# A change to a kernel

A Trainium2 kernel in raw Bass. Each change is traced through the code before it is run; then its result is given, and at the end why.

## The inputs

From the reference program:

~~~python
kernel_name = 'mk_adj_preln_d4_adj_256_7150a2'
~~~

The reference program's inputs, by name, type and shape:

~~~text
x: float32 [32, 512, 256]
adj: int32 [512, 512]
L0_gnn_W: float32 [256, 256]
L0_gnn_a: float32 [4, 128]
L1_gnn_mlp1_w: float32 [256, 512]
L1_gnn_mlp1_b: float32 [512]
L1_gnn_mlp2_w: float32 [512, 256]
L1_gnn_mlp2_b: float32 [256]
L1_gnn_W_fc: float32 [512, 512]
L1_gnn_a_fc: float32 [1024, 1]
L1_gnn_W_hand: float32 [256, 256]
L1_gnn_a_hand: float32 [512, 1]
L2_gnn_W: float32 [256, 256]
L2_gnn_a: float32 [512, 1]
L3_gnn_W: float32 [256, 256]
L3_gnn_a: float32 [512, 1]
~~~

## The kernel

This version passes the check below. Parts that the changes do not touch are left out, as marked.

~~~python
from contextlib import ExitStack
import concourse.bass as bass
from concourse import mybir
ALU = mybir.AluOpType
ACT = mybir.ActivationFunctionType
F32 = mybir.dt.float32
F32R = mybir.dt.float32r
I32 = mybir.dt.int32
U8 = mybir.dt.uint8
AXX = mybir.AxisListType.X
B, N, F = 32, 512, 256
NBLK = 4
TINY = 1e-37
EPS = 1e-5
SHIFT = 30.0
LANES = 3
LANE_BANKS = {0: (0, 1, 2), 1: (3, 4), 2: (5, 6), 3: (5, 6, 7)}
XSLOTS = 4
class Queues:
    PARTS = ("pe", "dve", "act", "pool", "sp")
    def __init__(self, nc, ctx):
        self.nc, self.ctx = nc, ctx
        self.q, self.sems, self.count = {}, {}, {}
        self.lane = "I"
        self.pending = {}
        self.rank = 0
    def emit(self, part, fn, sig=None, ns=60, by=1):
        waits = self.pending.pop((self.lane, part), [])
        token = None
        if sig is not None:
            name = f"{part}_{self.lane}_{STAGE_OF.get(sig, sig)}"
            if name not in self.sems:
                self.sems[name] = self.ctx.enter_context(self.nc.semaphore(name))
                self.count[name] = 0
            self.count[name] += by
            token = (name, self.count[name])
        self.q.setdefault((self.lane, part), []).append((fn, waits, token, by, ns, self.rank))
        return token
    def wait(self, part, *tokens):
        self.pending.setdefault((self.lane, part), []).extend(tokens)
    def bursts(self):
        start = {}
        for lane in {lane for lane, _ in self.q}:
            at = {part: 0 for part in self.PARTS if (lane, part) in self.q}
            free, done = dict.fromkeys(at, 0.0), {}
            moved = True
            while moved:
                moved = False
                for part in at:
                    queue = self.q[(lane, part)]
                    while at[part] < len(queue):
                        _, waits, token, _, ns, _ = queue[at[part]]
                        own = [w for w in waits if w[0].split("_")[1] == lane]
                        if not all(w in done for w in own):
                            break
                        t = max([free[part]] + [done[w] + LAT[w[0].split("_")[0], part] for w in own])
                        start[(lane, part, at[part])] = t
                        free[part] = t + ns
                        if token is not None:
                            done[token] = free[part]
                        at[part] += 1
                        moved = True
        rest = {}
        for (lane, part), queue in self.q.items():
            left = 0.0
            for n in range(len(queue) - 1, -1, -1):
                key = (lane, part, n)
                if n + 1 < len(queue) and start[(lane, part, n + 1)] - start[key] - queue[n][4] > PAUSE:
                    left = 0.0
                left += queue[n][4]
                rest[key] = left
        return rest
    def merge(self):
        assert not any(self.pending.values())
        rest = self.bursts()
        at = {k: 0 for k in self.q}
        free = dict.fromkeys(self.PARTS, 0.0)
        done = {}
        ready = {}
        order = {p: [] for p in self.PARTS}
        left = sum(len(v) for v in self.q.values())
        while left:
            best = {}
            for (lane, part), n in at.items():
                queue = self.q[(lane, part)]
                if n == len(queue):
                    continue
                key = (lane, part, n)
                if key not in ready:
                    waits = queue[n][1]
                    if not all(w in done for w in waits):
                        continue
                    ready[key] = max([done[w] + LAT[w[0].split("_")[0], part] for w in waits], default=0.0)
                start = max(free[part], ready[key])
                rank = (start, 0 if part == "pool" else rest[key], queue[n][5])
                if part not in best or rank < best[part][0]:
                    best[part] = (rank, lane)
            assert best, "the lanes wait for each other"
            part = min(best, key=lambda p: best[p][0][0])
            (start, _, _), lane = best[part]
            item = self.q[(lane, part)][at[(lane, part)]]
            at[(lane, part)] += 1
            left -= 1
            free[part] = start + (50 if part == "sp" else item[4])
            if item[2] is not None:
                done[item[2]] = start + item[4]
            order[part].append(item)
        return order
    def play(self, part, order, eng):
        seen = {}
        for fn, waits, token, by, _, _ in order[part]:
            for name, value in waits:
                if seen.get(name, 0) < value:
                    seen[name] = value
                    eng.wait_ge(self.sems[name], value)
            ins = fn(eng)
            if token is not None:
                ins.then_inc(self.sems[token[0]], by)
        for name, value in self.pending.pop(("end", part), []):
            eng.wait_ge(self.sems[name], value)
PAUSE = 300
STAGE_OF = {sig: stage for stage, sigs in {
    "norm": ("st", "mv", "ve", "rs", "hn", "hT", "hThi", "hTlo"),
    "score": ("sc", "tm", "TM", "T", "u", "u1", "u2", "E"),
    "sums": ("hs", "S", "Sb"),
    "P": ("row", "P", "Phi", "Plo"),
    "hw": ("h", "raw", "hwf", "hwhi", "hwlo", "hwhi0", "hwlo0", "wch", "wcl"),
    "mlp": ("m1", "m2", "o1hi", "o1lo", "o3hi", "o3lo"),
    "att": ("att", "att0", "attf", "Df", "D", "rD", "rrow"),
    "post": ("yT", "yTT", "y0", "e0", "x0", "m0", "x0b", "yf", "ef", "mf", "ef2", "gf", "resf", "o2", "o2hi", "o2lo",
             "yh", "yh2", "eh", "mh", "eh2", "gh", "gh2", "xh", "r3", "e2", "g2", "x2", "y3", "y32", "x3"),
    "load": ("whi", "wlo", "wT", "wTe", "wA", "wAh", "wAl", "az"),
    "mask": ("mrow", "emp", "mT", "mTe", "emp2", "self", "mask"),
}.items() for sig in sigs}
LAT = {(a, b): {"pe": 200, "dve": 120, "act": 145, "pool": 115, "sp": 1500}[a] + {"pe": 80, "act": 10}.get(b, 0)
       for a in Queues.PARTS for b in Queues.PARTS}
LAT.update({(a, a): 60 for a in Queues.PARTS})
LAT["pool", "dve"] = 70
def build(nc, x_d, adj_d, L0_W, L0_a, m1_w, m1_b, m2_w, m2_b, fc_w, fc_a, ha_w, ha_a, L2_W, L2_a, L3_W, L3_a, out_d):
    ctx = ExitStack()
    with ctx:
        def sb(name, shape, dt=F32):
            return ctx.enter_context(nc.sbuf_tensor(name, shape, dt))
        L = Queues(nc, ctx)
        emit, wait = L.emit, L.wait
        bank = [ctx.enter_context(nc.psum_tensor(f"bank{i}", [128, 512], F32)) for i in range(8)]
        bank_free = [() for _ in range(8)]
        turn = {0: 0, 1: 0, 2: 0, 3: 0}
        identr = sb("identr", [128, 128], F32R)
        ident = identr[:, :].bitcast(F32)
        kshift = sb("kshift", [128, 1])
        minus1 = sb("minus1", [128, 1])
        mhalf = sb("mhalf", [128, NBLK])
        maskT = {k: sb(f"mask_{k}", [128, NBLK, N], U8) for k in ("ne", "gt", "self")}
        empty = {k: sb(f"empty_{k}", [128, NBLK]) for k in ("ne", "gt")}
        b1 = sb("b1", [128, 4])
        b2 = sb("b2", [128, 2])
        def weights(name, kb, fo, nq):
            return {"hi": sb(name + "_hi", [128, kb, fo + nq], F32R),
                    "lo": sb(name + "_lo", [128, kb, fo + nq], F32R), "kb": kb, "fo": fo, "nq": nq}
        W0 = weights("w0", 2, 256, 8)
        WM1 = weights("wm1", 2, 512, 0)
        WFC = weights("wfc", 4, 512, 2)
        WM2 = weights("wm2", 4, 256, 0)
        WHA = weights("wha", 2, 256, 2)
        W2 = weights("w2", 2, 256, 2)
        W3 = weights("w3", 2, 256, 2)
        PARTS2 = ("hi", "lo")
        xs = [sb(f"x{i}", [128, NBLK, F]) for i in range(XSLOTS)]
        raw = [sb(f"raw{s}", [128, NBLK, 264]) for s in range(LANES)]
        X = [[raw[s][:, :, :].rearrange("p b n -> p (b n)")[:, 0:1024].rearrange("p (a n) -> p a n", a=2),
              sb(f"X{s}", [128, 2, 512])[:, :, :]] for s in range(LANES)]
        P = [{p: sb(f"P{s}{p}", [128, NBLK, N], F32R) for p in PARTS2} for s in range(LANES)]
        hT = [{p: P[s][p][:, 0:2, :] for p in PARTS2} for s in range(LANES)]
        oT = {p: sb(f"oT{p}", [128, 4, N], F32R) for p in PARTS2}
        rT = {p: sb(f"rT{p}", [128, 2, N], F32R) for p in PARTS2}
        hws = [{p: sb(f"hw{s}{p}", [128, NBLK, 264], F32R) for p in PARTS2} for s in range(LANES)]
        wdf = [{p: sb(f"wdf{s}{p}", [128, NBLK], F32R) for p in PARTS2} for s in range(LANES)]
        rowt = [sb(f"rowt{s}", [128, N]) for s in range(LANES)]
        NH = 4
        sm = [{
            "st": sb(f"st{s}", [128, NBLK, 6]), "mv": sb(f"mv{s}", [128, NBLK, 2]),
            "ve": sb(f"ve{s}", [128, NBLK]), "rs": sb(f"rs{s}", [128, NBLK]),
            "tm": sb(f"tm{s}", [128, NH]),
            "T": sb(f"T{s}", [128, NH]), "A": sb(f"A{s}", [128, 3, NH, NBLK]),
            "E": sb(f"E{s}", [128, 3, NH, NBLK]),
            "D": sb(f"D{s}", [128, NH, NBLK]), "rD": sb(f"rD{s}", [128, NH, NBLK]),
            "hs": sb(f"hs{s}", [128, 2]), "hsr": sb(f"hsr{s}", [128, 2, 2], F32R),
            "Sb": sb(f"Sb{s}", [128, F]),
        } for s in range(LANES)]
        P_free = [[()] * NBLK for _ in range(LANES)]
        raw_free = [()] * LANES
        st_free_of = [[(), ()] for _ in range(LANES)]
        hw_free = [()] * LANES
        rowt_free = [()] * LANES
        oT_free = ()
        rT_free = ()
        x_free = [()] * XSLOTS
        def take_bank(s):
            ring = LANE_BANKS[s]
            i = ring[turn[s] % len(ring)]
            turn[s] += 1
            assert bank_free[i] is not None
            wait("pe", *bank_free[i])
            bank_free[i] = None
            return i
        def f32(ap):
            return ap.bitcast(F32)
        def d_ns(n, psum=False):
            return (130 if psum else 65) + 1.04 * n
        def a_ns(n, ptr=0):
            return (144 if ptr else 52 if n < 280 else 94) + 0.83 * n
        def p_ns(n):
            return 60 + 2.2 * n
        TR_NS = 107
        L.lane, L.rank = "I", -1
        id_st = X[2][1][:, 0, 0:128]
        t0 = emit("pool", lambda e: e.memset(id_st, 0.0), "c0")
        wait("pool", t0)
        t0 = emit("pool", lambda e: e.affine_select(out=id_st, in_=id_st, compare_op=ALU.not_equal,
                                                      fill=1.0, base=0, pattern=[[-1, 128]],
                                                      channel_multiplier=1), "id")
        emit("pool", lambda e: e.memset(kshift[:, :], SHIFT))
        emit("pool", lambda e: e.memset(minus1[:, :], -1.0))
        t_const = emit("pool", lambda e: e.memset(mhalf[:, :], -0.5), "const")
        wait("dve", t0)
        t_id = emit("dve", lambda e: e.tensor_copy(identr[:, :], id_st), "idr")
        x_v = x_d.rearrange("n (p b) f -> n p b f", b=NBLK)
        o_v = out_d.rearrange("n (p b) f -> n p b f", b=NBLK)
        t_x = {}
        def load_x(b):
            wait("sp", *x_free[b % XSLOTS])
            t_x[b] = emit("sp", lambda e: e.dma_start(xs[b % XSLOTS][:, :, :], x_v[b]), f"xin{b % XSLOTS}",
                          ns=3000, by=16)
        load_x(0)
        wT = X[1][0]
        a_st = X[1][1][:, 0, 0:32].rearrange("p (k q) -> p k q", q=8)
        st_free = [[], [t_id]]
        misc = {"wT": (), "a": ()}
        def load_weights(w, w_d, a_fill):
            kb, fo, nq = w["kb"], w["fo"], w["nq"]
            wv = w_d.rearrange("(k p) n -> p k n", p=128)
            per = 1024 // fo
            tiles, toks, n_c = [], [], (kb + per - 1) // per
            for c in range(n_c):
                k0, k1 = c * per, min(kb, (c + 1) * per)
                dst = X[2][c].rearrange("p a n -> p (a n)")[:, 0:(k1 - k0) * fo].rearrange(
                    "p (k n) -> p k n", n=fo)
                wait("sp", *st_free[c])
                toks.append(emit("sp", lambda e, dst=dst, k0=k0, k1=k1: e.dma_start(dst, wv[:, k0:k1, :]),
                                 f"wl{c}", ns=3500, by=16))
                tiles += [dst[:, k, :] for k in range(k1 - k0)]
            ta_ = None
            if nq:
                wait("dve", *misc["a"])
                tz = emit("dve", lambda e: e.memset(a_st, 0.0), "az")
                wait("sp", tz)
                ta_ = a_fill()
            wait("act", *toks)
            for k in range(kb):
                th = emit("act", lambda e, k=k: e.copy(w["hi"][:, k, 0:fo], tiles[k]), "whi", ns=a_ns(fo))
            wait("dve", *toks, th)
            for k in range(kb):
                tl = emit("dve", lambda e, k=k: e.tensor_tensor(w["lo"][:, k, 0:fo], tiles[k], f32(w["hi"][:, k, 0:fo]),
                                                                ALU.subtract), "wlo", ns=d_ns(fo))
            free = [tl]
            if nq:
                ob = fo // 128
                wait("pe", *toks, ta_, t_id)
                for k in range(kb):
                    bk = take_bank(3)
                    for o in range(ob):
                        tw = emit("pe", lambda e, k=k, o=o, bk=bk: e.transpose(
                            bank[bk][:, o * 128:(o + 1) * 128], tiles[k][:, o * 128:(o + 1) * 128],
                            ident[:, :]), "wT", ns=TR_NS)
                    wait("dve", tw, *misc["wT"])
                    te = emit("dve", lambda e, bk=bk, ob=ob: e.tensor_copy(
                        wT[:, 0, 0:ob * 128], bank[bk][:, 0:ob * 128]), "wTe", ns=d_ns(ob * 128))
                    bank_free[bk] = (te,)
                    wait("pe", te)
                    bk = take_bank(3)
                    for o in range(ob):
                        tp = emit("pe", lambda e, o=o, bk=bk, ob=ob: e.matmul(
                            bank[bk][:, 0:nq], wT[:, 0, o * 128:(o + 1) * 128], a_st[:, o, 0:nq],
                            start=(o == 0), stop=(o == ob - 1)), "wA")
                    misc["wT"] = misc["a"] = (tp,)
                    wait("dve", tp)
                    te = emit("dve", lambda e, k=k, bk=bk: e.tensor_copy(w["hi"][:, k, fo:fo + nq], bank[bk][:, 0:nq]),
                              "wAh")
                    wait("dve", te)
                    te = emit("dve", lambda e, k=k, bk=bk: e.tensor_tensor(
                        w["lo"][:, k, fo:fo + nq], bank[bk][:, 0:nq], f32(w["hi"][:, k, fo:fo + nq]),
                        ALU.subtract), "wAl")
                    bank_free[bk] = (te,)
                free.append(tw)
            for c in range(n_c):
                st_free[c] = free
            return [tl] + ([te] if nq else [])
        def a_dma(dst, src):
            return emit("sp", lambda e: e.dma_start(dst, src, allow_slow_non_contiguous=True), "al", ns=2500, by=16)
        def fill_heads():
            for h in range(4):
                for t in range(2):
                    p0 = (h % 2) * 64
                    tok = a_dma(a_st[p0:p0 + 64, h // 2, t * 4 + h:t * 4 + h + 1],
                                L0_a[h, t * 64:(t + 1) * 64].rearrange("(p o) -> p o", o=1))
            return tok
        def fill_col(a_d, ob):
            def go():
                for t in range(2):
                    tok = a_dma(a_st[:, 0:ob, t],
                                a_d[t * ob * 128:(t + 1) * ob * 128, 0].rearrange("(k p) -> p k", p=128))
                return tok
            return go
        t_w = {}
        t_w["L0"] = load_weights(W0, L0_W, fill_heads)
        adj_v = adj_d.rearrange("(p b) j -> p b j", b=NBLK)
        wait("dve", *misc["wT"], *misc["a"])
        t_pe, t_red = (), ()
        for half in range(2):
# ... lines 321 to 326 left out
            for k, op in (("ne", ALU.not_equal), ("gt", ALU.is_gt)):
                t_m = emit("dve", lambda e, k=k, op=op, src=src, mrow=mrow: e.tensor_scalar(
                    mrow[k][:, :, :], src, 0.0, None, op), "mrow", ns=d_ns(1024))
            st_free[half] = [t_m]
            wait("dve", t_m)
# ... lines 332 to 361 left out
        t_bias = emit("sp", lambda e: e.dma_start(b1[:, :], m1_b.rearrange("(k p) -> p k", p=128),
                                                  allow_slow_non_contiguous=True), "b", ns=2500, by=16)
        t_bias = emit("sp", lambda e: e.dma_start(b2[:, :], m2_b.rearrange("(k p) -> p k", p=128),
                                                  allow_slow_non_contiguous=True), "b", ns=2500, by=16)
        t_w["m1"] = load_weights(WM1, m1_w, None)
        t_w["fc"] = load_weights(WFC, fc_w, fill_col(fc_a, 4))
        t_w["m2"] = load_weights(WM2, m2_w, None)
        t_w["ha"] = load_weights(WHA, ha_w, fill_col(ha_a, 2))
        t_w["L2"] = load_weights(W2, L2_W, fill_col(L2_a, 2))
        t_w["L3"] = load_weights(W3, L3_W, fill_col(L3_a, 2))
        ended = tuple(st_free[0]) + tuple(st_free[1]) + misc["wT"]
        for s_ in (1, 2):
            raw_free[s_] = ended
            st_free_of[s_] = [ended, ended]
        def mm3(out, a, b, first, last, sig=None, group=True, n=512):
            t = None
            for q, (u, v) in enumerate(((a[0], b[0]), (a[0], b[1]), (a[1], b[0]))):
                st, sp = first and q == 0, last and q == 2
                t = emit("pe", lambda e, u=u, v=v, st=st, sp=sp: e.matmul(
                    out, u, v, start=st, stop=sp, skip_group_check=not group),
                    sig if (sp and sig) else None, ns=max(107, n / 2.4)) or t
            return t
        def block_stats(s, x, b, t_in):
            m = sm[s]
            wait("dve", *t_in)
            t = emit("dve", lambda e: e.bn_stats(m["st"][:, b, :], x[:, b, :]), "st", ns=335)
            wait("dve", t)
            return emit("dve", lambda e: e.bn_aggr(m["mv"][:, b, :], m["st"][:, b, :]), "mv", ns=75)
        def layer_norm(s, x, t_mv):
            t = rstd(s, t_mv)
            return normalize(s, x, t)
        def rstd(s, t_mv):
            m = sm[s]
            wait("dve", t_mv)
            t = emit("dve", lambda e: e.tensor_scalar(m["ve"][:, :], m["mv"][:, :, 1], EPS, None, ALU.add), "ve")
            wait("pool", t, t_const)
            t = emit("pool", lambda e: e.tensor_tensor(m["rs"][:, :], m["ve"][:, :], mhalf[:, :], ALU.pow), "rs",
                     ns=960)
            return t
# ... lines 401 to 428 left out
        def scores(s, t_raw, alpha, nh):
# ... lines 430 to 436 left out
            for h in range(nh):
                t = emit("pe", lambda e, h=h: e.transpose(
                    bank[bm][:, h * 128:(h + 1) * 128], m["tm"][:, h:h + 1].broadcast_to([128, 128]),
                    ident[:, :]), "TM", ns=TR_NS)
            wait("dve", t)
# ... lines 442 to 445 left out
            wait("dve", t)
            Tb = m["T"][:, 0:nh].rearrange("p (h o) -> p h o", o=1).broadcast_to([128, nh, NBLK])
            t = emit("dve", lambda e: e.tensor_tensor(m["A"][:, 2, 0:nh, :], sc[:, 0:nh, :], Tb, ALU.add), "u")
            t_u = emit("dve", lambda e: e.tensor_tensor(m["A"][:, 0, 0:nh, :], sc[:, nh:2 * nh, :], Tb,
                                                        ALU.subtract), "u1")
            wait("dve", t)
            t = emit("dve", lambda e: e.tensor_scalar(m["A"][:, 2, 0:nh, :], m["A"][:, 2, 0:nh, :],
                                                      0.0, None, ALU.max), "u2")
            wait("act", t, t_const)
            for q, src, sc_ in ((2, 2, -(1.0 - alpha)), (1, 0, 1.0 - alpha), (0, 0, alpha)):
# ... lines 456 to 463 left out
        def row_of(s, src, t_src):
            wait("pe", t_src)
            bk = take_bank(s)
            for b in range(NBLK):
                t = emit("pe", lambda e, b=b: e.transpose(
                    bank[bk][:, b * 128:(b + 1) * 128], src[:, b:b + 1].broadcast_to([128, 128]),
                    ident[:, :]), "row", ns=TR_NS)
            return bk, t
        def build_P(s, h, mask, t_E, row):
            m = sm[s]
            bk, t_row = row
            rowv = bank[bk][:, :]
            if mask is None:
                wait("act", t_row, *rowt_free[s])
                t_row = emit("act", lambda e: e.copy(rowt[s][:, :], bank[bk][:, :]), "row", ns=478)
# ... lines 479 to 481 left out
            for j in range(NBLK):
                st = X[s][1][:, j % 2, :]
                wait("dve", t_row, t_E, *st_free_of[s][j % 2])
                r = m["E"][:, 1, h, j:j + 1]
                if mask is None:
                    t = emit("dve", lambda e, r=r, st=st: e.tensor_scalar(
                        st, rowv, r, None, ALU.max), "P", ns=340)
                    rowt_free[s] = (t,)
                else:
# ... lines 491 to 498 left out
                out.append(tl)
            if mask is not None:
                bank_free[bk] = (t,)
            return out
        def project_raw(s, src, w, t_src, f0):
# ... lines 504 to 516 left out
            return t, tp
        def scale_split(s, t_E, hw, free):
            m = sm[s]
            for b in range(NBLK):
                wj = m["E"][:, 0, 0, b:b + 1]
                wait("act", t_E, *free)
                t = emit("act", lambda e, b=b, wj=wj: e.activation(
                    hw["hi"][:, b, 0:256], raw[s][:, b, 0:256], ACT.Copy, scale=wj), "hwhi", ns=400)
                wait("dve", t, *free)
                t = emit("dve", lambda e, b=b, wj=wj: e.scalar_tensor_tensor(
                    hw["lo"][:, b, 0:256], raw[s][:, b, 0:256], wj, f32(hw["hi"][:, b, 0:256]),
                    ALU.mult, ALU.subtract), "hwlo", ns=396)
            raw_free[s] = (t,)
            return t
        def project_scaled(s, src, w, t_E, hw, free, fs):
            m, kb = sm[s], w["kb"]
            for b in range(NBLK):
# ... lines 534 to 538 left out
                wj = m["E"][:, 0, 0, b:b + 1]
                wait("act", tp, t_E, *free)
                t = emit("act", lambda e, b=b, bk=bk, wj=wj: e.activation(
                    hw["hi"][:, b, 0:256], bank[bk][:, 0:256], ACT.Copy, scale=wj), "hwhi", ns=358)
                wait("dve", t, t_E, *free)
                t = emit("dve", lambda e, b=b, bk=bk, wj=wj: e.scalar_tensor_tensor(
                    hw["lo"][:, b, 0:256], bank[bk][:, 0:256], wj, f32(hw["hi"][:, b, 0:256]),
                    ALU.mult, ALU.subtract), "hwlo", ns=396)
                bank_free[bk] = (t,)
            return t, tp
        def weight_columns(src, hi, lo, t_E, free):
            wait("dve", t_E, *free)
            t = emit("dve", lambda e: e.tensor_copy(hi, src), "wch")
            wait("dve", t)
            return emit("dve", lambda e: e.tensor_tensor(lo, src, f32(hi), ALU.subtract), "wcl")
        def column_sums(s, w, t_hs):
# ... lines 555 to 562 left out
            for k in range(2):
                a = tuple(m["hsr"][:, k, p:p + 1].broadcast_to([128, 128]) for p in range(2))
                t = mm3(bank[bk][:, 0:256], a, (w["hi"][:, k, 0:256], w["lo"][:, k, 0:256]), k == 0, k == 1, "S", n=256)
            wait("act", t)
# ... lines 567 to 570 left out
        def gat256(s, src, w, t_src, alpha, mask, evacuate):
# ... lines 572 to 577 left out
            t_P = build_P(s, 0, mask, t_E, row)
            hw, free = hws[s], hw_free[s]
            wc = m["E"][:, 0, 0, :].rearrange("p (b o) -> p b o", o=1).broadcast_to([128, NBLK, 2])
            t_c = weight_columns(wc, hw["hi"][:, :, 256:258], hw["lo"][:, :, 256:258], t_E, free)
            t_h = scale_split(s, t_E, hw, free)
            wait("pe", t_h, t_c)
            for i in range(NBLK):
# ... lines 585 to 591 left out
                td = emit("dve", lambda e, bk=bk, i=i: e.tensor_scalar(
                    m["D"][:, 0, i:i + 1], bank[bk][:, 256:257], TINY, None, ALU.max), "D", ns=66)
                wait("dve", td)
                td = emit("dve", lambda e, i=i: e.reciprocal(m["rD"][:, 0, i:i + 1], m["D"][:, 0, i:i + 1]), "rD",
# ... lines 596 to 599 left out
        def blocks(tile):
            return tile.rearrange("p a (b n) -> p (a b) n", n=256)
        t_layer = {}
        def layer0(b):
# ... lines 604 to 609 left out
            t_c0, t_E = scores(s, t_raw, 0.2, 4)
            hw, free = hws[s], hw_free[s]
            hv = {p: hw[p][:, :, :].rearrange("p b (h n) -> p b h n", n=66) for p in PARTS2}
            row = row_of(s, m["E"][:, 2, 0, :], t_c0)
            rv = raw[s][:, :, 0:256].rearrange("p b (h n) -> p b h n", n=64)
            wait("dve", t_E)
            for bl in range(NBLK):
                wb = m["E"][:, 0, :, bl:bl + 1].broadcast_to([128, 4, 64])
                t = emit("dve", lambda e, bl=bl, wb=wb: e.tensor_tensor(rv[:, bl], rv[:, bl], wb, ALU.mult), "hwf",
                         ns=d_ns(256))
            for bp in range(2):
                bs = slice(2 * bp, 2 * bp + 2)
                wait("act", t, *free)
                for bl in (2 * bp, 2 * bp + 1):
                    t1 = emit("act", lambda e, bl=bl: e.copy(hv["hi"][:, bl, :, 0:64], rv[:, bl]), "hwhi0", ns=307)
                wait("pool", t1, *free)
                for bl in (2 * bp, 2 * bp + 1):
                    t_hw = emit("pool", lambda e, bl=bl: e.tensor_tensor(
# ... lines 628 to 631 left out
            t_P = build_P(s, 0, maskT["ne"], t_E, row)
            wc = m["E"][:, 0, :, :].rearrange("p h (b o) -> p b h o", o=1).broadcast_to([128, NBLK, 4, 2])
            t_c = weight_columns(wc, hv["hi"][:, :, :, 64:66], hv["lo"][:, :, :, 64:66], t_E, free)
            wait("pe", t_hw, t_c)
            y_free = raw_free[s]
            for h in range(4):
# ... lines 638 to 659 left out
                wait("dve", t)
                t = emit("dve", lambda e, ov=ov, h=h: e.tensor_scalar(m["D"][:, h, :], ov[:, :, 64], TINY, None,
                                                                      ALU.max), "D", ns=66)
                wait("dve", t)
                t = emit("dve", lambda e, h=h: e.reciprocal(m["rD"][:, h, :], m["D"][:, h, :]), "rD", ns=70)
                rb = m["rD"][:, h, :].rearrange("p (i o) -> p i o", o=1).broadcast_to([128, NBLK, 64])
                y = X[s][0][:, h % 2, 0:256].rearrange("p (i n) -> p i n", n=64)
                ex = X[s][0][:, h % 2, 256:512].rearrange("p (i n) -> p i n", n=64)
# ... lines 668 to 687 left out
        def layer1a(b):
# ... lines 689 to 697 left out
            for fo in range(4):
                bk = take_bank(s)
                cols = slice(fo * 128, (fo + 1) * 128)
                for k in range(2):
                    wait("pe", t_h[k])
                    tp = mm3(bank[bk][:, :], (WM1["hi"][:, k, cols], WM1["lo"][:, k, cols]),
                             (hT[s]["hi"][:, k, :], hT[s]["lo"][:, k, :]), k == 0, k == 1, "m1")
                st = X[s][fo // 2][:, fo % 2, :]
# ... lines 706 to 723 left out
            row = row_of(s, m["E"][:, 2, 0, :], t_c0)
            t_P = build_P(s, 0, None, t_E, row)
            hw = hws[s]
            t_c = weight_columns(m["E"][:, 0, 0, :], wdf[s]["hi"][:, :], wdf[s]["lo"][:, :], t_E, hw_free[s])
            t_hw = scale_split(s, t_E, hw, hw_free[s])
            def attend_f(fo):
                bk = take_bank(s)
                fc = slice((fo % 2) * 128, (fo % 2 + 1) * 128)
                for j in range(NBLK):
                    tt = mm3(bank[bk][:, :], (hw["hi"][:, j, fc], hw["lo"][:, j, fc]),
                             (P[s]["hi"][:, j, :], P[s]["lo"][:, j, :]), j == 0, j == NBLK - 1, "attf")
                return bk, tt
            def post_y(fo, f):
                bk, t_at = f
                q = fo % 2
                wait("dve", t_at, t_rr, *raw_free[s])
                ty = emit("dve", lambda e: e.tensor_tensor(ta[:, q, :], bank[bk][:, :], rrow[:, :], ALU.mult),
                          "yf", ns=602)
                bank_free[bk] = (ty,)
                wait("act", ty, *st_free_of[s][q])
                te = emit("act", lambda e: e.activation(tb[:, q, :], ta[:, q, :], ACT.Exp), "ef", ns=520)
                return ty, te
            def post_pair(fos, t_e, t_proj):
                pair = [(n, fo, ta[:, fo % 2, :], tb[:, fo % 2, :]) for n, fo in enumerate(fos)]
                t, tr = [None, None], [None, None]
                for n, fo, y, ex in pair:
                    wait("dve", t_e[n])
                    t[n] = emit("dve", lambda e, ex=ex: e.tensor_scalar(ex, ex, 1.0, None, ALU.min), "mf",
                                ns=d_ns(256))
                for n, fo, y, ex in pair:
# ... lines 754 to 767 left out
                td = t[1]
                t_o2 = [None, None]
                for n, fo, y, ex in pair:
                    wait("act", t[n], t_proj)
# ... lines 772 to 782 left out
            for j in range(NBLK):
                wait("pe", t_P[j])
                t = mm3(bank[bk][:, :], tuple(wdf[s][p][:, j:j + 1].broadcast_to([128, 128]) for p in PARTS2),
                        (P[s]["hi"][:, j, :], P[s]["lo"][:, j, :]), j == 0, j == NBLK - 1, "Df")
            rrow = rowt[s]
# ... lines 788 to 815 left out
        def layer1b(b):
            nonlocal oT_free, rT_free
            s, x, o = b % LANES, xs[b % XSLOTS], oT
            m = sm[s]
            ta, tb = X[s]
            tA, tB = blocks(ta), blocks(tb)
            wait("pe", *t_w["m2"])
            wait("act", t_bias)
            bks = [take_bank(s), take_bank(s)]
            for fo, k in ((0, 2), (0, 3), (1, 2), (1, 3), (0, 0), (1, 0), (0, 1), (1, 1)):
                cols = slice(fo * 128, (fo + 1) * 128)
                wait("pe", t_layer["1a", b][k])
                t_m = mm3(bank[bks[fo]][:, :], (WM2["hi"][:, k, cols], WM2["lo"][:, k, cols]),
                          (o["hi"][:, k, :], o["lo"][:, k, :]), k == 2, k == 1, "m2")
                if k == 1:
                    bks[fo] = (bks[fo], t_m)
            oT_free = (t_m,)
            t_os = []
            for fo, (bk, tp) in enumerate(bks):
                wait("act", tp, *raw_free[s])
                t = emit("act", lambda e, bk=bk, fo=fo: e.activation(
                    ta[:, fo, :], bank[bk][:, :], ACT.Relu, bias=b2[:, fo:fo + 1]), "m2", ns=571)
                bank_free[bk] = (t,)
                wait("act", t, *rT_free)
                t_hs = emit("act", lambda e, fo=fo: e.activation(
                    rT["hi"][:, fo, :], ta[:, fo, :], ACT.Copy, accum_out=m["hs"][:, fo:fo + 1]), "o3hi",
                    ns=571)
                eng = ("pool", "dve")[fo]
                wait(eng, t_hs, *rT_free)
                t_o = emit(eng, lambda e, fo=fo: e.tensor_tensor(
                    rT["lo"][:, fo, :], ta[:, fo, :], f32(rT["hi"][:, fo, :]), ALU.subtract), "o3lo",
                    ns=(1225, 602)[fo])
                t_os.append(t_o)
            raw_free[s] = tuple(t_os)
            t_S = column_sums(s, WHA, t_hs)
            def turn_back(bp):
                bk = take_bank(s)
                for bb in range(2):
                    for k in range(2):
                        out = bank[bk][:, bb * 256 + k * 128:bb * 256 + (k + 1) * 128]
                        cols = slice((2 * bp + bb) * 128, (2 * bp + bb + 1) * 128)
                        for p in PARTS2:
                            tr = emit("pe", lambda e, out=out, k=k, cols=cols, p=p,
                                      st=(bb == 0 and k == 0 and p == "hi"):
                                      e.matmul(out, rT[p][:, k, cols], identr[:, :], start=st,
                                               stop=(p == "lo"), skip_group_check=True),
                                      "r3" if (bb, k, p) == (1, 1, "lo") else None, ns=54)
                return bk, tr
            wait("pe", *t_os)
            bk, tr = turn_back(0)
            wait("act", tr, *rowt_free[s])
            t_row = emit("act", lambda e, bk=bk: e.copy(rowt[s][:, :], bank[bk][:, :]), "r3", ns=520)
            bank_free[bk] = (t_row,)
            ends, r3, t_y, t_x2 = {}, {}, {}, {}
            def start(i, bk, td):
                wait("act", td, *raw_free[s])
                t_y[i] = emit("act", lambda e: e.activation(
                    tA[:, i, :], bank[bk][:, 0:256], ACT.Copy, scale=m["rD"][:, 0, i:i + 1]), "yh", ns=400)
                t_bk = t_y[i]
                third(i - 2)
                second(i - 1)
                first(i)
                return (t_bk,)
            def first(i):
                wait("dve", t_y[i], t_S)
                t = emit("dve", lambda e: e.scalar_tensor_tensor(
                    tA[:, i, :], m["Sb"][:, :], empty["gt"][:, i:i + 1], tA[:, i, :], ALU.mult, ALU.add), "yh2",
                    ns=396)
                wait("act", t, *st_free_of[s][0], *st_free_of[s][1])
                t_y[i] = emit("act", lambda e: e.activation(tB[:, i, :], tA[:, i, :], ACT.Exp), "eh", ns=307)
            def second(i):
                if i < 0:
                    return
                wait("dve", t_y[i])
                t = emit("dve", lambda e: e.tensor_scalar(tB[:, i, :], tB[:, i, :], 1.0, None, ALU.min), "mh",
                         ns=200)
                wait("act", t)
                t_y[i] = emit("act", lambda e: e.activation(tB[:, i, :], tB[:, i, :], ACT.Exp,
                                                            bias=minus1[:, 0:1]), "eh2", ns=400)
                if i < 2:
                    r3v, t3 = rowt[s][:, i * 256:(i + 1) * 256], t_row
                else:
                    if 1 not in r3:
                        r3[1] = turn_back(1)
                    bk, t3 = r3[1]
                    r3v = bank[bk][:, (i - 2) * 256:(i - 1) * 256]
                wait("dve", t3)
                ends[i] = emit("dve", lambda e: e.scalar_tensor_tensor(
                    tA[:, i, :], tA[:, i, :], 0.0, r3v, ALU.max, ALU.add), "gh", ns=335)
                if i == 3:
                    bank_free[bk] = (ends[i],)
            def third(i):
                if i < 0:
                    return
                xb = x[:, i, :]
                wait("dve", ends[i], t_y[i])
                t = emit("dve", lambda e: e.scalar_tensor_tensor(
                    tA[:, i, :], tB[:, i, :], -1.0, tA[:, i, :], ALU.add, ALU.add), "gh2", ns=335)
                wait("dve", t)
                t = emit("dve", lambda e: e.scalar_tensor_tensor(
                    xb, tA[:, i, :], 0.0, xb, ALU.max, ALU.add), "xh", ns=335)
                t_x2[i] = t
                ends[i] = block_stats(s, x, i, (t,))
            wait("pe", *t_w["ha"])
            gat256(s, rT, WHA, (t_os[0], t_os[1]), 0.2, maskT["gt"], start)
            third(2)
            second(3)
            third(3)
            rT_free = (r3[1][1],)
            rowt_free[s] = (t_x2[1],)
            raw_free[s] = (t_x2[3],)
            st_free_of[s] = [(t_x2[3],), (t_x2[3],)]
            t_layer["1b", b] = ends[3]
        def layer2(b):
            s, x = b % LANES, xs[b % XSLOTS]
            m = sm[s]
            ta, tb = X[s]
            tA, tB = blocks(ta), blocks(tb)
            t_h = layer_norm(s, x, t_layer["1b", b])
            t_e, t_x2, ends = {}, {}, {}
            def start(i, bk, td):
                wait("act", td, *raw_free[s], *st_free_of[s][0], *st_free_of[s][1])
                emit("act", lambda e: e.activation(
                    tA[:, i, :], bank[bk][:, 0:256], ACT.Relu, scale=m["rD"][:, 0, i:i + 1]), "rl2", ns=358)
                t_e[i] = emit("act", lambda e: e.activation(
                    tB[:, i, :], bank[bk][:, 0:256], ACT.Exp, scale=m["rD"][:, 0, i:i + 1]), "e2", ns=358)
                if i:
                    finish(i - 1)
                return (t_e[i],)
            def finish(i):
                xb = x[:, i, :]
                wait("dve", t_e[i])
                t = emit("dve", lambda e: e.scalar_tensor_tensor(
                    tA[:, i, :], tB[:, i, :], 1.0, tA[:, i, :], ALU.min, ALU.add), "g2", ns=335)
                wait("dve", t)
                t_x2[i] = emit("dve", lambda e: e.scalar_tensor_tensor(
                    xb, tA[:, i, :], -1.0, xb, ALU.add, ALU.add), "x2", ns=335)
                ends[i] = block_stats(s, x, i, (t_x2[i],))
            wait("pe", *t_w["L2"])
            gat256(s, hT[s], W2, t_h, 0.2, maskT["self"], start)
            finish(3)
            raw_free[s] = (t_x2[3],)
            st_free_of[s] = [(t_x2[3],), (t_x2[3],)]
            t_layer[2, b] = ends[3]
        t_store = {}
        def layer3(b):
            s, x = b % LANES, xs[b % XSLOTS]
            m = sm[s]
            tA = blocks(X[s][0])
            t_h = layer_norm(s, x, t_layer[2, b])
            t_S = column_sums(s, W3, t_h[1])
            if b + LANES < B:
                entry(b + LANES)
            t_y = {}
            def start(i, bk, td):
                wait("act", td, *raw_free[s])
                t_y[i] = emit("act", lambda e: e.activation(
                    tA[:, i, :], bank[bk][:, 0:256], ACT.Copy, scale=m["rD"][:, 0, i:i + 1]), "y3", ns=400)
                if i:
                    finish(i - 1)
                return (t_y[i],)
            def finish(i):
                xb = x[:, i, :]
                wait("dve", t_y[i], t_S)
                t = emit("dve", lambda e: e.scalar_tensor_tensor(
                    tA[:, i, :], m["Sb"][:, :], empty["ne"][:, i:i + 1], tA[:, i, :], ALU.mult, ALU.add), "y32",
                    ns=396)
                wait("dve", t)
                t_y[i] = emit("dve", lambda e: e.scalar_tensor_tensor(
                    xb, tA[:, i, :], 0.0, xb, ALU.max, ALU.add), "x3", ns=335)
            wait("pe", *t_w["L3"])
            gat256(s, hT[s], W3, t_h, 0.01, maskT["ne"], start)
            finish(3)
            raw_free[s] = (t_y[3],)
            wait("sp", t_y[3])
            t_store[b] = emit("sp", lambda e: e.dma_start(o_v[b], x[:, :, :]), f"out{b % XSLOTS}", ns=3000, by=16)
            x_free[b % XSLOTS] = (t_store[b],)
        def entry(b):
            s, x = b % LANES, xs[b % XSLOTS]
            for bl in range(NBLK):
                t = block_stats(s, x, bl, (t_x[b],))
            t_layer["rs", b] = rstd(s, t)
        def load(b):
            if b < B:
                L.lane, L.rank = "X", b
                load_x(b)
        for b in range(1, LANES):
            load(b)
        for b in range(B):
            load(b + LANES)
            L.lane, L.rank = f"L{b % LANES}", b
            if b < LANES:
                entry(b)
            for stage in (layer0, layer1a, layer1b, layer2, layer3):
                stage(b)
        for b in range(max(0, B - XSLOTS), B):
            L.pending.setdefault(("end", "sp"), []).append(t_store[b])
        ends = L.pending.pop(("end", "sp"))
        order = L.merge()
        L.pending[("end", "sp")] = ends
        block = ctx.enter_context(nc.Block())
        @block.sync
        def _(e):
            L.play("sp", order, e)
        @block.tensor
        def _(e):
            L.play("pe", order, e)
        @block.vector
        def _(e):
            L.play("dve", order, e)
        @block.scalar
        def _(e):
            L.play("act", order, e)
        @block.gpsimd
        def _(e):
            L.play("pool", order, e)
_INS = ["x", "adj", "L0_gnn_W", "L0_gnn_a", "L1_gnn_mlp1_w", "L1_gnn_mlp1_b", "L1_gnn_mlp2_w", "L1_gnn_mlp2_b",
        "L1_gnn_W_fc", "L1_gnn_a_fc", "L1_gnn_W_hand", "L1_gnn_a_hand", "L2_gnn_W", "L2_gnn_a", "L3_gnn_W",
        "L3_gnn_a"]
def kernel(**inputs):
    import numpy as _np
    import concourse.bacc as _bacc
    from concourse import mybir as _mybir
    from concourse.bass_utils import run_bass_kernel_spmd as _run
    nc = _bacc.Bacc("TRN2", target_bir_lowering=False, num_devices=1)
    arrays, args = {}, []
    for name in _INS:
        a = _np.ascontiguousarray(inputs[name])
        arrays[f"in_{name}_dram"] = a
        args.append(nc.dram_tensor(f"in_{name}_dram", a.shape, _mybir.dt.from_np(a.dtype), kind="ExternalInput").ap())
    args.append(nc.dram_tensor("out_0_dram", (B, N, F), F32, kind="ExternalOutput").ap())
    build(nc, *args)
    r = _run(nc, [arrays], core_ids=[0])
    return r.results[0]["out_0_dram"]
~~~

## The check

Each version is built for the chip and then run in the instruction-level simulator with its race detector on. The run must end, and the outputs must be finite and agree with the reference within bounds. A version can fail by a data race, a semaphore race, a deadlock, NaN or inf, wrong values, a read of memory that it has not written, or a refusal by the build. The simulator fills memory that was never written with NaN and refuses most reads of bytes that still belong to an earlier tile. The race detector takes semaphore waits and drains, with what follows from them, as order. Queue order serves between TensorE's matmuls and transposes, except in the row-tile case below; on another engine it does not order a compute instruction's write after an earlier compute instruction's read, whatever the distance. It also counts as data races, when nothing orders them, two engines on one PSUM bank and 32-partition quadrant, reads included; two matmuls from different row tiles of one tiling mode into one bank and quadrant; and two Pool instructions in which different Q7 cores both read or both write the same 16 partitions, the cores being counted from each operand's start partition. A wait on an engine's compute instruction covers its earlier compute instructions. Most reads of SBUF or PSUM bytes last written under another tensor's name are refused, padding included.

## Change 1, to the kernel above

~~~diff
--- before.py
+++ after.py
@@ -14,7 +14,7 @@
 EPS = 1e-5
 SHIFT = 30.0
 LANES = 3
-LANE_BANKS = {0: (0, 1, 2), 1: (3, 4), 2: (5, 6), 3: (5, 6, 7)}
+LANE_BANKS = {0: (0, 1, 2), 1: (3, 4), 2: (5, 6), 3: (5, 6)}
 XSLOTS = 4
 class Queues:
     PARTS = ("pe", "dve", "act", "pool", "sp")
@@ -101,6 +101,8 @@
             item = self.q[(lane, part)][at[(lane, part)]]
             at[(lane, part)] += 1
             left -= 1
+            if part == "pe" and free[part] and start - free[part] > IDLE:
+                order[part] += [(self.idle, (), None, 0, 213, 0)] * int((start - free[part]) * FILL / 213)
             free[part] = start + (50 if part == "sp" else item[4])
             if item[2] is not None:
                 done[item[2]] = start + item[4]
@@ -119,6 +121,7 @@
         for name, value in self.pending.pop(("end", part), []):
             eng.wait_ge(self.sems[name], value)
 PAUSE = 300
+IDLE, FILL = 700, 0.8
 STAGE_OF = {sig: stage for stage, sigs in {
     "norm": ("st", "mv", "ve", "rs", "hn", "hT", "hThi", "hTlo"),
     "score": ("sc", "tm", "TM", "T", "u", "u1", "u2", "E"),
@@ -1011,6 +1014,8 @@
         for b in range(max(0, B - XSLOTS), B):
             L.pending.setdefault(("end", "sp"), []).append(t_store[b])
         ends = L.pending.pop(("end", "sp"))
+        idle_in = WM1["hi"][:, 0, :]
+        L.idle = lambda e: e.matmul(bank[7][:, :], identr[:, :], idle_in, start=True, stop=True)
         order = L.merge()
         L.pending[("end", "sp")] = ends
         block = ctx.enter_context(nc.Block())
~~~

### Trace

1. Hunks in order.
   - `LANE_BANKS[3]` goes from `(5, 6, 7)` to `(5, 6)`. This affects `take_bank(3)` in the load phase.
   - `merge` puts extra items in `order["pe"]` when the modelled PE gap exceeds `IDLE`. Each has no waits and no token.
   - `IDLE, FILL = 700, 0.8` are constants.
   - `L.idle` is a matmul that writes all of bank 7 and reads `identr` and `WM1["hi"][:, 0, :]`. It is set before `merge`.

2. Ring of lane 3: `ring[turn[s] % len(ring)]` gives 5, 6, 5, 6 in `load_weights`. For k=0 the transpose takes 5 and `wA` takes 6. For k=1 the transpose takes 5 again, with `wait("pe", *bank_free[5])` set to the first `te`. Each bank has a release tuple by then, so the `is not None` assert holds in the printed code. The mask's own bank use is left out (lines 332 to 361). Lanes 0, 1 and 2 use banks 0-6 only, so on the printed lines bank 7 belongs to the fill alone.

3. Operand legality. `identr` is F32R [128,128] and stationary. `WM1["hi"]` is F32R with kb=4-wide storage? Correction: `weights("wm1", 2, 512, 0)` gives [128, 2, 512], so the slice is [128, 512]. The output is 512 fp32, one 2 KiB bank, which the Trainium skill gives as the limit of one matmul. `start=True` clears written-bits in bank 7 only, so no open group elsewhere is touched.

4. Call form: `self.idle` is an instance attribute holding a one-argument lambda, and `play` calls `fn(eng)`. The token is None, so no increment is added. Semaphore values and `count` are unchanged, and no new wait can deadlock.

5. Is `identr` ready at the first fill? A fill needs `free["pe"]` non-zero, hence an earlier PE item. In lane I the first PE item follows `wait("pe", *toks, ta_, t_id)`. `t_id` is the DVE copy into `identr`, so a fill behind that item sees it written.

6. When does the first fill come? Model for W0 (kb=2, fo=256, one chunk):
   - The `wl0` DMA starts near 50 and is done near 3550. PE sees it after 1580, near 5130. The `a_dma` tokens (2500 ns each, issued 50 apart) are of the same order or earlier.
   - PE runs two transposes for k=0, 107 each, and is free near 5345.
   - ACT: two `whi` copies of about 264 from 5060, ending near 5590.
   - DVE: `wlo` from about 5735, two of 331, ending near 6400. Then `wTe` (331) ends near 6730.
   - PE's next lane-I item, `wA`, is ready near 6930. The gap is about 1585.
   
   Even with DVE idle the gap would be 200 + 331 + 200 = 731, above 700. The count is int(1585 * 0.8 / 213) = 5.

7. Could other lanes fill that gap? Lane L0 needs `t_x[0]`: 3000 + 1500 = 4500, then four `bn_stats`/`bn_aggr` pairs near 2000, then `rs` at 960 on Pool. That is past 7500 before any normalized block. Part of `normalize` is left out, but it consumes `rs`. Lanes 1 and 2 wait further. So fills do go in before the first `wA`.

8. Who has written `WM1["hi"]` by then? Only `load_weights(WM1, m1_w, None)`, through the ACT `whi` copy. It is emitted after W0, after the adj masks and after the bias loads. Its `wait("sp", *st_free[c])` reaches `t_m` from the mask stage. DVE issues `t_m` behind `wait("dve", *misc["wT"], *misc["a"])`, which is the last `wA` token of W0. That `wA` stands behind the fills on PE, and matmuls complete in program order. The WM1 write is therefore strictly after these fill reads, on every schedule. No earlier instruction writes the `wm1_hi` tensor; staging uses `X[2]`.

9. Race or unwritten read? For the first fills the chain in step 8 orders read before write, so they are not a race with the ACT copy. They read bytes nobody has written. Later fills in front of the first PE wait covering m1's copy could race with the ACT write, but come later. NaN would land in bank 7, which nobody reads, so outputs would not carry it.

10. Weighing: the bank ring, call form and operand shapes hold. The certain fault, met first, is the fill matmul placed between W0's first transposes and its `wA`, reading `WM1["hi"][:, 0, :]` before any load. A possible later race ranks below it. The forecast is a refused read of never-written memory.

Verdict before the run: it reads memory that it has not written, or goes out of bounds (chance of passing: 4 in 100).

### Result

The version read memory that it had not written, or went out of bounds.

~~~text
RuntimeError: Attempt to read data for sbuf tensor wm1_hi (id: 19) accessed memory that's uninitialized
~~~

## Why change 1 failed

Another version passed the same check. Against the failing version:

~~~diff
--- before.py
+++ after.py
@@ -120,7 +120,7 @@
                 ins.then_inc(self.sems[token[0]], by)
         for name, value in self.pending.pop(("end", part), []):
             eng.wait_ge(self.sems[name], value)
-PAUSE = 300
+PAUSE = 400
 IDLE, FILL = 700, 0.8
 STAGE_OF = {sig: stage for stage, sigs in {
     "norm": ("st", "mv", "ve", "rs", "hn", "hT", "hThi", "hTlo"),
@@ -1014,7 +1014,7 @@
         for b in range(max(0, B - XSLOTS), B):
             L.pending.setdefault(("end", "sp"), []).append(t_store[b])
         ends = L.pending.pop(("end", "sp"))
-        idle_in = WM1["hi"][:, 0, :]
+        idle_in = identr[:, :].rearrange("p (o n) -> p o n", o=1).broadcast_to([128, 4, 128])
         L.idle = lambda e: e.matmul(bank[7][:, :], identr[:, :], idle_in, start=True, stop=True)
         order = L.merge()
         L.pending[("end", "sp")] = ends
~~~

`merge` puts fills into `order["pe"]` with empty waits wherever the modelled PE gap exceeds `IDLE`. Each one reads `idle_in = WM1["hi"][:, 0, :]`, which is `wm1_hi`, the tensor in the message.

The first such gap comes inside W0. The `wl0` data reach PE near 5130 and two transposes end near 5344. The next item, `wA`, waits for `wTe`, which stands behind two `whi` copies and two `wlo` subtractions, and is ready near 6928 if lane I has the DVE to itself. `merge` shares the DVE with the `bn_stats` and `bn_aggr` of lanes L0 to L2, ready from 4500 on, so `wA` may come later. The gap is therefore at least about 1584, which gives at least int(1584 * 0.8 / 213) = 5 fills. `load_weights(WM1, m1_w, None)` comes much later, so nothing has written those bytes. Which fill tripped the check is not printed; likely the first of these.

The deciding rule is the check's refusal of unwritten bytes, confirmed by the message. The repair reads `identr` instead, as 4 × 128 = 512 columns. `t_id` covers it at PE's first wait, so this is a cure. The `PAUSE` edit only alters merge ranking and is not needed for it.

On a chip the likely outcome is no harm: the product goes to bank 7, which no printed line reads, and the Trainium skill's PSUM page confines the `start=True` clearing to that bank. Not run.

The trace in hindsight. The forecast was right, by the true cause. Steps 6 and 8 decided it: at least five fills before the first `wA`, and no writer of `wm1_hi` by then. Recounted: 5344, 5589, 6396, 6728, 6928 and 1584 all agree with the trace's rounded values, as do the 731 floor and the 7500 for lane L0. Step 6 is inexact in one point: it times the DVE for lane I alone, while the statistics that step 7 counts for lane L0 run on the same DVE, so 6930, 1585 and the count of 5 are lower bounds. The 731 floor and the conclusion stand.

Step 8 leans on `st_free` staying as `[t_m]` through the left-out mask lines, and step 7 on the partly unseen `normalize`; step 2 leaves the mask's banks open. The result settles the unwritten read. The later race with the ACT copy, raised in step 9, was never reached; the passing version no longer reads `WM1` in a fill, so it does not have it.

To carry over. When filler instructions without waits are inserted wherever a modelled gap appears, find the earliest place one can land and check that every operand has been written by then and is covered by an earlier wait on that engine.
